# A change to a kernel

A Trainium2 kernel in raw Bass. Each change is traced through the code before it is run; then its result is given, and at the end why.

## The inputs

From the reference program:

~~~python
kernel_name = 'mk_conv_preact_d2_conv_nchw128_4916a9'
~~~

The reference program's inputs, by name, type and shape:

~~~text
x: float32 [8, 128, 256, 256]
L0_conv_w_c1: float32 [128, 512]
L0_conv_b_c1: float32 [128]
L0_conv_bn1_g: float32 [128]
L0_conv_bn1_b: float32 [128]
L0_conv_dw_w: float32 [128, 1, 3, 3]
L0_conv_dw_b: float32 [128]
L0_conv_gn_g: float32 [128]
L0_conv_gn_b: float32 [128]
L0_conv_pw1_w: float32 [128, 128]
L0_conv_pw1_b: float32 [128]
L0_conv_pw2_w: float32 [128, 128]
L0_conv_pw2_b: float32 [128]
L0_conv_w_c2: float32 [512, 128]
L0_conv_b_c2: float32 [512]
L0_conv_bn2_g: float32 [512]
L0_conv_bn2_b: float32 [512]
L1_conv_kernel: float32 [4, 4]
~~~

## The kernel

This version passes the check below. Parts that the changes do not touch are left out, as marked.

~~~python
import numpy as np
import concourse.bass as bass
from concourse import mybir
from contextlib import ExitStack
F32 = mybir.dt.float32
F32R = mybir.dt.float32r
BF16 = mybir.dt.bfloat16
ALU = mybir.AluOpType
ACT = mybir.ActivationFunctionType
AX = mybir.AxisListType
B, C, H, W = 8, 128, 256, 256
HW = H * W
H2, W2 = H // 2, W // 2
HW2 = H2 * W2
GRP = 4
NG = C // GRP
EPS = 1e-5
BANK = 512
TAPS = 9
BN_W = 6
V_BC1, V_BN1G, V_BN1B, V_DWB, V_GNG, V_GNB, V_PW1B, V_PW2B = range(8)
V_BC2, V_BN2G, V_BN2B, V_DWW = 8, 12, 16, 20
V_ALL = V_DWW + TAPS
K_ID = 0
K_G4 = K_ID + C
K_GM = K_G4 + C
K_TM = K_GM + NG
K_HM = K_TM + 4 * 128
K_H1 = K_HM + 2 * 4 * 128
K_ALL = K_H1 + W
HALO_ROWS = 3
Q_STEP = 32
HALO_P = 2 * Q_STEP + 4 * HALO_ROWS
# ... lines 34 to 54 left out
    def __init__(self, engine, semaphore, base=0):
        self.engine, self.semaphore, self.base, self.n = engine, semaphore, base, 0
    def link(self, instruction):
        self.n += 1
        instruction.then_inc(self.semaphore, 1)
        self.engine.wait_ge(self.semaphore, self.base + self.n)
def build(nc, x, vec, wc1, pw1, pw2, wc2, kern, halo_k, const, out):
    z_d = nc.dram_tensor("z_scratch", (C, B, HW2), F32, kind="Internal").ap()
    u_d = nc.dram_tensor("u_scratch", (C, B, HW2), F32, kind="Internal").ap()
    y_d = nc.dram_tensor("y_scratch", (B, C, H, W), F32, kind="Internal").ap()
    with ExitStack() as keep:
        def sbk(name, shape, dt=F32):
            return keep.enter_context(nc.sbuf_tensor(name, shape, dt))
        K = sbk("constants", [128, K_ALL])
        V = sbk("vectors", [128, V_ALL])
        KR = sbk("blur_taps", [128, 16])
        HK = sbk("blur_halo_taps", [128, 4])
# ... lines 72 to 85 left out
        sem = lambda name: keep.enter_context(nc.semaphore(name))
# ... lines 87 to 93 left out
ROWS1 = 16
CH1 = H // ROWS1
NS = 11
AGAIN = 6
LOADS = CH1 + AGAIN
LINKS1 = 5
def conv_position(load):
    return load - AGAIN
def phase_conv1(nc, kp, x, vec, wc1, kern, halo_k, const, z_d):
    K, V, n128 = kp["K"], kp["V"], kp["n128"]
    CW = ROWS1 * W
    ZW = CW // 4
    with ExitStack() as ctx:
        sb = lambda name, shape, dt=F32: ctx.enter_context(nc.sbuf_tensor(name, shape, dt))
        ps = lambda name, shape: ctx.enter_context(nc.psum_tensor(name, shape, F32))
        sem = kp["sem"]
        ring = sb("x_ring", [128, NS, CW])
        stats = sb("x_stats", [128, CH1 * CW // BANK, BN_W])
        w_ph = sb("w_phase", [128, 4, C])
        w_f = sb("w_folded", [128, 4, C])
# ... lines 114 to 139 left out
        s_evac = sem("z_evacuated")
        s_sq = sem("z_squared")
        s_zst = [sem(f"z_stored{i}") for i in range(2)]
        xv = x.rearrange("b c h w -> b c (h w)")
        block = ctx.enter_context(nc.Block())
        def chunk_of(load):
            return load if load < CH1 else load - CH1
        @block.sync
        def _(sp):
            n = 0
            for dst, src in ((K[:], const), (V[:], vec), (w_sub, wc1), (kp["KR"][:], kern),
                             (kp["HK"][:], halo_k)):
                sp.dma_start(dst, src).then_inc(s_const, 16)
            with sp.Fori(0, B) as b:
                for load in range(LOADS):
                    before = load - NS
                    if 0 <= before < AGAIN:
                        sp.wait_ge(s_stat, b * CH1 + before + 1)
                    elif before >= 0:
                        sp.wait_ge(s_conv, b * CH1 + CH1 + conv_position(before) + 1)
                    else:
                        sp.wait_ge(s_conv, b * CH1 + conv_position(load + NS) + 1)
                    c0 = chunk_of(load) * CW
                    sp.dma_start(ring[:, load % NS, :],
                                 xv[bass.ds(b, 1), :, c0:c0 + CW].rearrange("b c n -> c (b n)")
                                 ).then_inc(s_x[load % NS], 16)
        @block.gpsimd
        def _(pool):
            pool.memset(kp["neg_half"][:], -0.5).then_inc(s_set, 1)
            pool.memset(n128[:], 1.0 / C).then_inc(s_set, 1)
            pool.memset(kp["quarter"][:], 1.0 / GRP).then_inc(s_set, 1)
            pool.wait_ge(s_set, 3)
            with pool.Fori(0, B) as b:
                pool.wait_ge(s_ve, b + 1)
                nc.gpsimd.tensor_tensor(rs[:], ve[:], kp["neg_half"][:, 0:1], ALU.pow).then_inc(s_rs, 1)
        @block.vector
        def _(dve):
            dve.wait_ge(s_const, 16 * 5)
            pair = w_sub.rearrange("p (a b) o -> p a b o", b=2)
            nc.vector.tensor_tensor(t_ab[:, 0:2, :], pair[:, :, 0, :], pair[:, :, 1, :], ALU.add).then_inc(s_prep, 1)
            nc.vector.tensor_tensor(t_ab[:, 2:4, :], pair[:, :, 0, :], pair[:, :, 1, :], ALU.subtract).then_inc(s_prep, 1)
            dve.wait_ge(s_prep, 2)
            tp = t_ab.rearrange("p (a b) o -> p a b o", b=2)
            wp = w_ph[:].rearrange("p (a b) o -> p a b o", b=2)
            nc.vector.tensor_tensor(wp[:, :, 0, :], tp[:, :, 0, :], tp[:, :, 1, :], ALU.add).then_inc(s_prep, 1)
            nc.vector.tensor_tensor(wp[:, :, 1, :], tp[:, :, 0, :], tp[:, :, 1, :], ALU.subtract).then_inc(s_prep, 1)
            dve.wait_ge(s_prep, 4)
            nc.vector.tensor_scalar(w_ph[:], w_ph[:], 0.5, None, ALU.mult).then_inc(s_prep, 1)
            dve.wait_ge(s_prep, 5)
            with dve.Fori(0, B) as b:
                for c in range(CH1):
                    dve.wait_ge(s_x[c % NS], b * 32 + 16 * (c // NS + 1))
                    for k in range(CW // BANK):
                        ins = nc.vector.bn_stats(stats[:, c * (CW // BANK) + k, :],
                                                 ring[:, c % NS, k * BANK:(k + 1) * BANK])
                    ins.then_inc(s_stat, 1)
                dve.wait_ge(s_stat, b * CH1 + CH1)
                nc.vector.memset(waiter[:], 0.0)
                nc.vector.bn_aggr(mv[:], stats[:].rearrange("p a b -> p (a b)")).then_inc(s_mv, 1)
                dve.wait_ge(s_mv, b * 2 + 1)
                ch = Chain(dve, s_link, b * LINKS1)
                dve.wait_ge(s_avg, b * 2 + 1)
                ch.link(nc.vector.tensor_copy(kp["x_gmean"][:, bass.ds(b, 1)], small[:, 0:1]))
                ch.link(nc.vector.tensor_copy(kp["x_cmean"][:, bass.ds(b, 1)], mv[:, 0:1]))
                ch.link(nc.vector.tensor_tensor(d[:], mv[:, 0:1], small[:, 0:1], ALU.subtract))
                ch.link(nc.vector.scalar_tensor_tensor(d[:], d[:], d[:], mv[:, 1:2], ALU.mult, ALU.add))
                ch.link(nc.vector.tensor_copy(negb[:], small[:, 0:1]))
                nc.vector.tensor_copy(mv[:, 1:2], d[:]).then_inc(s_mv, 1)
                dve.wait_ge(s_avg, b * 2 + 2)
                nc.vector.tensor_scalar(ve[:], small[:, 1:2], EPS, None, ALU.add).then_inc(s_ve, 1)
                dve.wait_ge(s_rs, b + 1)
                nc.vector.tensor_scalar(w_f[:], w_ph[:], rs[:], None, ALU.mult).then_inc(s_fold, 1)
                dve.wait_ge(s_bmm, b + 1)
                dve.wait_ge(s_sq, b * CH1)
                nc.vector.tensor_scalar(bias[:], small[:, 2:3], -1.0, None, ALU.mult).then_inc(s_bias, 1)
                assert ch.n == LINKS1
        @block.tensor
        def _(pe):
            pe.sem_inc(s_conv, CH1)
            pe.wait_ge(s_const, 16 * 5)
            pe.wait_ge(s_set, 3)
            with pe.Fori(0, B) as b:
                pe.wait_ge(s_mv, b * 2 + 1)
                nc.tensor.matmul(small[:, 0:1], K[:, K_G4:K_G4 + C], mv[:, 0:1], start=True, stop=True).then_inc(s_avg, 1)
                pe.wait_ge(s_mv, b * 2 + 2)
                nc.tensor.matmul(small[:, 1:2], K[:, K_G4:K_G4 + C], mv[:, 1:2], start=True, stop=True).then_inc(s_avg, 1)
                pe.wait_ge(s_fold, b + 1)
                for p in range(4):
                    ins = nc.tensor.matmul(small[:, 2:3], w_f[:, p, :], negb[:], start=(p == 0), stop=(p == 3))
                ins.then_inc(s_bmm, 1)
                for q in range(CH1):
                    load = q + AGAIN
                    pe.wait_ge(s_x[load % NS], b * 32 + 16 * (load // NS + 1))
                    if q >= 3:
                        pe.wait_ge(s_sq, b * CH1 + q - 2)
                    else:
                        pe.wait_ge(s_sq, b * CH1)
                    px = ring[:, load % NS, :].rearrange("c (i a j e) -> c a e i j", a=2, e=2, j=W2)
                    for half in range(2):
                        rows = slice(half * 4, half * 4 + 4)
                        for p in range(4):
                            ins = nc.tensor.matmul(zp[q % 3][:, half * BANK:(half + 1) * BANK],
                                                   w_f[:, p, :], px[:, p // 2, p % 2, rows, :],
                                                   start=(p == 0), stop=(p == 3))
                    ins.then_inc(s_conv, 1)
        @block.scalar
        def _(act):
            zv = z_d.rearrange("c b n -> b c n")
            with act.Fori(0, B) as b:
                act.wait_ge(s_bias, b + 1)
                for q in range(CH1):
                    act.wait_ge(s_conv, b * CH1 + CH1 + q + 1)
                    act.wait_ge(s_zst[q % 2], b * 16 * (CH1 // 2) + 16 * (q // 2))
                    nc.scalar.activation(zt[:, q % 2, :], zp[q % 3][:], ACT.Identity, bias=bias[:],
                                         accum_out=kp["z_sum"][:, bass.ds(b * CH1 + q, 1)]).then_inc(s_evac, 1)
                    act.wait_ge(s_evac, b * CH1 + q + 1)
                    nc.scalar.activation(zp[q % 3][:], zp[q % 3][:], ACT.Square, bias=bias[:],
                                         accum_out=kp["z_sq"][:, bass.ds(b * CH1 + q, 1)]).then_inc(s_sq, 1)
                    chunk = chunk_of(q + AGAIN)
                    act.dma_start(zv[bass.ds(b, 1), :, chunk * ZW:(chunk + 1) * ZW].rearrange("b c n -> c (b n)"),
                                  zt[:, q % 2, :]).then_inc(s_zst[q % 2], 16)
            for i in range(2):
                act.wait_ge(s_zst[i], 16 * B * CH1 // 2)
R2 = BANK // W2
STEPS = H2 // R2
PE_TAPS = 5
LINKS_LN = 6
def phase_mix(nc, kp, pw1, pw2, z_d, u_d):
    K, V, n128, neg_half = kp["K"], kp["V"], kp["n128"], kp["neg_half"]
    gram = kp["gram"]
    DVE_TAPS = TAPS - PE_TAPS
    with ExitStack() as ctx:
        sb = lambda name, shape, dt=F32: ctx.enter_context(nc.sbuf_tensor(name, shape, dt))
        ps = lambda name, shape: ctx.enter_context(nc.psum_tensor(name, shape, F32))
        sem = kp["sem"]
        plane = sb("h_plane", [128, H2 + 2, W2 + 2])
        o_buf = sb("depthwise_out", [128, STEPS, BANK])
        z_in = sb("z_in", [128, 4, BANK])
        diag = sb("tap_diagonals", [128, PE_TAPS, C])
        w1 = sb("pw1_weights", [128, C])
        w1f = sb("pw1_folded", [128, C])
        w2 = sb("pw2_weights", [128, C])
# ... lines 282 to 299 left out
        s_lk = sem("vector_link2")
        s_lk_tap = sem("tap_link")
        s_lk_ln = sem("layer_norm_link")
        s_pow = sem("pow_wanted2")
# ... lines 304 to 316 left out
        s_p2 = sem("pw2_ready")
        s_u = sem("u_ready")
        s_tr = sem("u_transposed_psum")
        s_ut = sem("u_transposed_sbuf")
        s_gm = sem("gram_step_done")
        s_ust = [sem(f"u_stored{i}") for i in range(4)]
        zv = z_d.rearrange("c b n -> b c n")
        uv = u_d.rearrange("c b n -> b c n")
        block = ctx.enter_context(nc.Block())
        def tap(k, j):
            kh, kw = k // 3, k % 3
            return plane[:, j * R2 + kh:j * R2 + kh + R2, kw:kw + W2]
        def rows_of(j):
            return plane[:, 1 + j * R2:1 + (j + 1) * R2, 1:1 + W2]
        @block.sync
        def _(sp):
            sp.dma_start(w1[:], pw1).then_inc(s_w, 16)
            sp.dma_start(w2[:], pw2).then_inc(s_w, 16)
            with sp.Fori(0, B) as b:
                for j in range(STEPS):
                    sp.wait_ge(s_h, b * (STEPS + 1) + j + 1)
                    sp.dma_start(z_in[:, j % 4, :],
                                 zv[bass.ds(b, 1), :, j * BANK:(j + 1) * BANK].rearrange("b c n -> c (b n)")
                                 ).then_inc(s_z[j % 4], 16)
                for j in range(STEPS):
                    sp.wait_ge(s_u, b * STEPS + j + 1)
                    sp.dma_start(uv[bass.ds(b, 1), :, j * BANK:(j + 1) * BANK].rearrange("b c n -> c (b n)"),
                                 u_t[:, j % 4, :]).then_inc(s_ust[j % 4], 16)
            for i in range(4):
                sp.wait_ge(s_ust[i], 16 * B * STEPS // 4)
        @block.gpsimd
        def _(pool):
            pool.memset(plane[:].rearrange("p a b -> p (a b)"), 0.0).then_inc(s_zero, 1)
            pool.memset(u_tr[:, :, :, C:C + 1], 1.0).then_inc(s_zero, 1)
            pool.wait_ge(s_pow, 1)
            nc.gpsimd.tensor_tensor(t[:, 3:4], t[:, 2:3], neg_half[:, 0:1], ALU.pow).then_inc(s_rs, 1)
            with pool.Fori(0, B) as b:
                pool.wait_ge(s_pow, b + 2)
                nc.gpsimd.tensor_tensor(t[:, 3:4], t[:, 2:3], neg_half[:, 0:1], ALU.pow).then_inc(s_rs, 1)
        @block.vector
        def _(dve):
            N = float(B * HW2)
            lk = Chain(dve, s_lk)
            lk.link(nc.vector.memset(gram[:], 0.0))
            lk.link(nc.vector.reduce_sum(t[:, 0:1], kp["z_sum"][:], AX.X))
            lk.link(nc.vector.reduce_sum(t[:, 1:2], kp["z_sq"][:], AX.X))
            lk.link(nc.vector.tensor_scalar(t[:, 0:2], t[:, 0:2], 1.0 / N, None, ALU.mult))
            lk.link(nc.vector.tensor_tensor(t[:, 4:5], t[:, 0:1], t[:, 0:1], ALU.mult))
            lk.link(nc.vector.tensor_tensor(t[:, 4:5], t[:, 1:2], t[:, 4:5], ALU.subtract))
            nc.vector.tensor_scalar(t[:, 2:3], t[:, 4:5], EPS, None, ALU.add).then_inc(s_pow, 1)
            lk.link(nc.vector.tensor_tensor(t[:, 5:6], t[:, 0:1], V[:, V_BC1:V_BC1 + 1], ALU.add))
            lk.link(nc.vector.tensor_tensor(t[:, 6:7], V[:, V_BC1:V_BC1 + 1], t[:, 5:6], ALU.subtract))
            dve.wait_ge(s_rs, 1)
            lk.link(nc.vector.tensor_tensor(bn1_a[:], t[:, 3:4], V[:, V_BN1G:V_BN1G + 1], ALU.mult))
            nc.vector.scalar_tensor_tensor(bn1_d[:], t[:, 6:7], bn1_a[:], V[:, V_BN1B:V_BN1B + 1],
                                           ALU.mult, ALU.add).then_inc(s_bn1, 1)
            for k in range(PE_TAPS):
                nc.vector.tensor_scalar(diag[:, k, :], K[:, K_ID:K_ID + C], V[:, V_DWW + k:V_DWW + k + 1],
                                        None, ALU.mult).then_inc(s_bn1, 1)
            dve.wait_ge(s_w, 32)
            with dve.Fori(0, B) as b:
                taps = Chain(dve, s_lk_tap, b * STEPS * DVE_TAPS)
                for j in range(STEPS):
                    dve.wait_ge(s_dw, b * STEPS + j + 1)
                    for n, k in enumerate(range(PE_TAPS, TAPS)):
                        ins = nc.vector.scalar_tensor_tensor(
                            o_buf[:, j, :].rearrange("p (r c) -> p r c", c=W2), tap(k, j),
                            V[:, V_DWW + k:V_DWW + k + 1],
                            (dw_p[j % 2][:] if n == 0 else o_buf[:, j, :]).rearrange("p (r c) -> p r c", c=W2),
                            ALU.mult, ALU.add)
                        taps.link(ins)
                    nc.vector.bn_stats(bst[:, j, :], o_buf[:, j, :]).then_inc(s_o, 1)
                ln = Chain(dve, s_lk_ln, b * LINKS_LN)
                dve.wait_ge(s_o, (b + 1) * STEPS)
                nc.vector.memset(waiter[:], 0.0)
                ln.link(nc.vector.bn_aggr(mv[:], bst[:].rearrange("p a b -> p (a b)")))
                nc.vector.tensor_tensor(t[:, 0:1], mv[:, 0:1], V[:, V_DWB:V_DWB + 1], ALU.add).then_inc(s_lnm, 1)
                dve.wait_ge(s_lna, b * 2 + 1)
                dve.wait_ge(s_lnm, b * 2 + 1)
                ln.link(nc.vector.tensor_tensor(t[:, 4:5], t[:, 0:1], small[:, 0:1], ALU.subtract))
                ln.link(nc.vector.tensor_tensor(t[:, 5:6], V[:, V_DWB:V_DWB + 1], small[:, 0:1], ALU.subtract))
                nc.vector.scalar_tensor_tensor(t[:, 1:2], t[:, 4:5], t[:, 4:5], mv[:, 1:2],
                                               ALU.mult, ALU.add).then_inc(s_lnm, 1)
                dve.wait_ge(s_lna, b * 2 + 2)
                nc.vector.tensor_scalar(t[:, 2:3], small[:, 1:2], EPS, None, ALU.add).then_inc(s_pow, 1)
                dve.wait_ge(s_rs, b + 2)
                ln.link(nc.vector.tensor_tensor(t[:, 6:7], t[:, 3:4], V[:, V_GNG:V_GNG + 1], ALU.mult))
                ln.link(nc.vector.tensor_scalar(w1f[:], w1[:], t[:, 6:7], None, ALU.mult))
                nc.vector.scalar_tensor_tensor(t[:, 7:8], t[:, 5:6], t[:, 6:7], V[:, V_GNB:V_GNB + 1],
                                               ALU.mult, ALU.add).then_inc(s_ln, 1)
                dve.wait_ge(s_lnb, b + 1)
                nc.vector.tensor_tensor(b1[:], small[:, 2:3], V[:, V_PW1B:V_PW1B + 1], ALU.add).then_inc(s_b1, 1)
                for j in range(STEPS):
                    dve.wait_ge(s_p2, b * STEPS + j + 1)
                    dve.wait_ge(s_ust[j % 4], b * 16 * (STEPS // 4) + 16 * (j // 4))
                    if j >= 4:
                        dve.wait_ge(s_tr, b * STEPS + j - 3)
                    nc.vector.scalar_tensor_tensor(
                        u_t[:, j % 4, :].rearrange("p (r c) -> p r c", c=W2),
                        p2_p[:].rearrange("p (r c) -> p r c", c=W2), V[:, V_PW2B:V_PW2B + 1],
                        rows_of(j), ALU.add, ALU.add).then_inc(s_u, 1)
                dve.wait_ge(s_gm, (b + 1) * STEPS)
                ln.link(nc.vector.tensor_tensor(gram[:], gram[:], g_p[:, 0:C + 1], ALU.add))
                assert ln.n == LINKS_LN
        @block.tensor
        def _(pe):
            pe.wait_ge(s_bn1, 1 + PE_TAPS)
            pe.wait_ge(s_w, 32)
            pe.wait_ge(s_zero, 2)
            with pe.Fori(0, B) as b:
                for j in range(STEPS):
                    pe.wait_ge(s_h, 4 + b * (STEPS + 1) + j + 2)
                    if j >= 2:
                        pe.wait_ge(s_lk_tap, b * STEPS * DVE_TAPS + (j - 2) * DVE_TAPS + 1)
                    else:
                        pe.wait_ge(s_lk_tap, b * STEPS * DVE_TAPS)
                    for k in range(PE_TAPS):
                        ins = nc.tensor.matmul(dw_p[j % 2][:], diag[:, k, :], tap(k, j),
                                               start=(k == 0), stop=(k == PE_TAPS - 1))
                    ins.then_inc(s_dw, 1)
                pe.wait_ge(s_lnm, b * 2 + 1)
                nc.tensor.matmul(small[:, 0:1], n128[:], t[:, 0:1], start=True, stop=True).then_inc(s_lna, 1)
                pe.wait_ge(s_lnm, b * 2 + 2)
                nc.tensor.matmul(small[:, 1:2], n128[:], t[:, 1:2], start=True, stop=True).then_inc(s_lna, 1)
                pe.wait_ge(s_ln, b + 1)
                nc.tensor.matmul(small[:, 2:3], w1[:], t[:, 7:8], start=True, stop=True).then_inc(s_lnb, 1)
                def pw1_step(j):
                    if j >= 2:
                        pe.wait_ge(s_g1, b * STEPS + j - 1)
                    nc.tensor.matmul(p1_p[j % 2][:], w1f[:], o_buf[:, j, :], start=True, stop=True).then_inc(s_p1, 1)
                def pw2_step(j):
                    pe.wait_ge(s_g1, b * STEPS + j + 1)
                    pe.wait_ge(s_u, b * STEPS + j)
                    nc.tensor.matmul(p2_p[:], w2[:], v_t[:, j % 2, :], start=True, stop=True).then_inc(s_p2, 1)
                def transpose_step(j):
                    pe.wait_ge(s_u, b * STEPS + j + 1)
                    if j >= 2:
                        pe.wait_ge(s_ut, b * STEPS + j - 1)
                    for q in range(4):
                        ins = nc.tensor.transpose(tr_p[j % 2][:, q * C:(q + 1) * C],
                                                  u_t[:, j % 4, q * C:(q + 1) * C], K[:, K_ID:K_ID + C])
                    ins.then_inc(s_tr, 1)
                def gram_step(j):
                    pe.wait_ge(s_ut, b * STEPS + j + 1)
                    for q in range(4):
                        ins = nc.tensor.matmul(g_p[:, 0:C + 1], u_tr[:, j % 2, q, 0:C], u_tr[:, j % 2, q, :],
                                               start=(j == 0 and q == 0), stop=(j == STEPS - 1 and q == 3))
                    ins.then_inc(s_gm, 1)
                pw1_step(0)
                for j in range(STEPS + 2):
                    if j + 1 < STEPS:
                        pw1_step(j + 1)
                    if j < STEPS:
                        pw2_step(j)
                    if 1 <= j <= STEPS:
                        transpose_step(j - 1)
                    if j >= 2:
                        gram_step(j - 2)
        @block.scalar
        def _(act):
            act.sem_inc(s_h, 4)
            act.wait_ge(s_bn1, 1)
            act.wait_ge(s_zero, 2)
            with act.Fori(0, B) as b:
                act.wait_ge(s_u, b * STEPS)
                for j in range(STEPS):
                    act.wait_ge(s_z[j % 4], b * 16 * (STEPS // 4) + 16 * (j // 4 + 1))
                    nc.scalar.activation(rows_of(j), z_in[:, j % 4, :].rearrange("p (r c) -> p r c", c=W2),
                                         ACT.Gelu, scale=bn1_a[:], bias=bn1_d[:]).then_inc(s_h, 1)
                act.wait_ge(s_h, 4 + b * (STEPS + 1) + STEPS)
                act.sem_inc(s_h, 1)
                act.wait_ge(s_b1, b + 1)
                def evacuate(j):
                    act.wait_ge(s_tr, b * STEPS + j + 1)
                    if j >= 2:
                        act.wait_ge(s_gm, b * STEPS + j - 1)
                    nc.scalar.activation(u_tr[:, j % 2, :, 0:C], tr_p[j % 2][:].rearrange("p (q c) -> p q c", c=C),
                                         ACT.Copy).then_inc(s_ut, 1)
                for j in range(STEPS):
                    act.wait_ge(s_p1, b * STEPS + j + 1)
                    if j >= 2:
                        act.wait_ge(s_p2, b * STEPS + j - 1)
                    nc.scalar.activation(v_t[:, j % 2, :], p1_p[j % 2][:], ACT.Gelu, bias=b1[:]).then_inc(s_g1, 1)
                    if j >= 1:
                        evacuate(j - 1)
                evacuate(STEPS - 1)
ROWS3 = 16
UNITS3 = H // ROWS3
UW = ROWS3 * W // 4
def phase_conv2(nc, kp, wc2, x, u_d, y_d):
    K, V, neg_half, gram = kp["K"], kp["V"], kp["neg_half"], kp["gram"]
    bn2_a, bn2_d = kp["bn2_a"], kp["bn2_d"]
    with ExitStack() as ctx:
        sb = lambda name, shape, dt=F32: ctx.enter_context(nc.sbuf_tensor(name, shape, dt))
        ps = lambda name, shape: ctx.enter_context(nc.psum_tensor(name, shape, F32))
# ... lines 512 to 530 left out
        s_rs = sem("rstd_ready3")
        s_bn2 = sem("bn2_ready")
        s_x = [sem(f"x_in{i}") for i in range(4)]
        s_u = [sem(f"u_in_loaded{i}") for i in range(4)]
        s_mm = sem("conv2_half_done")
        s_ge = sem("gelu2_half_done")
        s_bf = sem("pair_sums_done")
        s_half = sem("residual_added")
        s_y = sem("y_ready")
        s_sq = sem("y_squared")
        s_yst = [sem(f"y_stored{i}") for i in range(4)]
        uv = u_d.rearrange("c b n -> b c n")
        xv = x.rearrange("b c h w -> b c (h w)")
        yv = y_d.rearrange("b c h w -> b c (h w)")
        XW = ROWS3 * W
        block = ctx.enter_context(nc.Block())
        @block.sync
        def _(sp):
            sp.dma_start(w[:], wc2).then_inc(s_w, 16)
            with sp.Fori(0, B) as b:
                for k in range(UNITS3):
                    i = k % 4
                    sp.wait_ge(s_mm, b * 2 * UNITS3 + 2 * k + 2)
                    sp.dma_start(u_t[:, i, :], uv[bass.ds(b, 1), :, k * UW:(k + 1) * UW].rearrange("b c n -> c (b n)")
                                 ).then_inc(s_u[i], 16)
                    sp.wait_ge(s_yst[i], b * 16 * (UNITS3 // 4) + 16 * (k // 4))
                    sp.dma_start(x_t[:, i, :], xv[bass.ds(b, 1), :, k * XW:(k + 1) * XW].rearrange("b c n -> c (b n)")
                                 ).then_inc(s_x[i], 16)
        @block.gpsimd
        def _(pool):
            pool.wait_ge(s_v, 5)
            nc.gpsimd.tensor_tensor(t4[:, 2, :], t4[:, 1, :], neg_half[:, 0:4], ALU.pow).then_inc(s_rs, 1)
            pool.sem_inc(s_bf, 2)
            with pool.Fori(0, B) as b:
                for k in range(UNITS3):
                    pool.wait_ge(s_ge, b * 2 * UNITS3 + 2 * k + 4)
                    pool.wait_ge(s_y, b * UNITS3 + k + 1)
                    gp = g_t[:, k % 2].rearrange("p (a b) n -> p a b n", b=2)
                    nc.gpsimd.tensor_tensor(s_t[:, k % 2, 0:2, :], gp[:, :, 0, :], gp[:, :, 1, :], ALU.add)
                    nc.gpsimd.tensor_tensor(s_t[:, k % 2, 2:4, :], gp[:, :, 0, :], gp[:, :, 1, :],
                                            ALU.subtract).then_inc(s_bf, 1)
        @block.vector
        def _(dve):
            N = float(B * HW2)
            lk = Chain(dve, s_lk)
            dve.sem_inc(s_y, 2)
            lk.link(nc.vector.memset(ones[:], 1.0))
            lk.link(nc.vector.tensor_scalar(neg_gm[:], kp["x_gmean"][:], -1.0, None, ALU.mult))
            nc.vector.tensor_scalar(mean_u[:], gram[:, C:C + 1], 1.0 / N, None, ALU.mult).then_inc(s_v, 1)
            dve.wait_ge(s_p, 1)
            nc.vector.tensor_copy(mean_row[:], cp[0][0:1, 0, 0:C]).then_inc(s_v, 1)
            dve.wait_ge(s_p, 2)
            nc.vector.scalar_tensor_tensor(cov[:], gram[:, 0:C], 1.0 / N, cp[0][:, 1, 0:C],
                                           ALU.mult, ALU.subtract).then_inc(s_v, 1)
            dve.wait_ge(s_p, 3)
            nc.vector.tensor_tensor(prod[:], w[:], cp[0][:, 2, :], ALU.mult).then_inc(s_v, 1)
            dve.wait_ge(s_p, 4)
            b2 = V[:, V_BC2:V_BC2 + 4]
            lk.link(nc.vector.tensor_tensor(t4[:, 0, :], cp[0][:, 3, 0:4], b2, ALU.add))
            nc.vector.tensor_scalar(t4[:, 1, :], cp[0][:, 3, 4:8], EPS, None, ALU.add).then_inc(s_v, 1)
            lk.link(nc.vector.tensor_tensor(t4[:, 3, :], b2, t4[:, 0, :], ALU.subtract))
            dve.wait_ge(s_rs, 1)
            lk.link(nc.vector.tensor_tensor(bn2_a[:], t4[:, 2, :], V[:, V_BN2G:V_BN2G + 4], ALU.mult))
            lk.link(nc.vector.tensor_tensor(t4[:, 4, :], t4[:, 3, :], bn2_a[:], ALU.mult))
            nc.vector.tensor_tensor(bn2_d[:], t4[:, 4, :], V[:, V_BN2B:V_BN2B + 4], ALU.add).then_inc(s_bn2, 1)
            with dve.Fori(0, B) as b:
                for k in range(UNITS3):
                    i = k % 4
                    dve.wait_ge(s_bf, b * UNITS3 + k + 3)
                    dve.wait_ge(s_x[i], b * 16 * (UNITS3 // 4) + 16 * (k // 4 + 1))
                    xp = x_t[:, i, :].rearrange("c (i a j e) -> c a e i j", a=2, e=2, j=W2)
                    sums = s_t[:, k % 2].rearrange("c s (i j) -> c s i j", j=W2)
                    for a in range(2):
                        for e in range(2):
                            ins = nc.vector.scalar_tensor_tensor(xp[:, a, e], sums[:, 2 * a], 0.5, xp[:, a, e],
                                                                 ALU.mult, ALU.add)
                    ins.then_inc(s_half, 1)
                    dve.wait_ge(s_half, b * UNITS3 + k + 1)
                    for a in range(2):
                        for e in range(2):
                            ins = nc.vector.scalar_tensor_tensor(xp[:, a, e], sums[:, 2 * a + 1], (0.5, -0.5)[e],
                                                                 xp[:, a, e], ALU.mult, ALU.add)
                    ins.then_inc(s_y, 1)
        @block.tensor
        def _(pe):
            pe.sem_inc(s_mm, 8)
            pe.wait_ge(s_w, 16)
            pe.wait_ge(s_v, 1)
            nc.tensor.matmul(cp[0][0:1, 0, 0:C], mean_u[:], K[:, K_ID:K_ID + C], start=True, stop=True).then_inc(s_p, 1)
            pe.wait_ge(s_v, 2)
            nc.tensor.matmul(cp[0][:, 1, 0:C], mean_row[:], mean_row[:], start=True, stop=True).then_inc(s_p, 1)
            pe.wait_ge(s_v, 3)
            nc.tensor.matmul(cp[0][:, 2, :], cov[:], w[:], start=True, stop=True).then_inc(s_p, 1)
            pe.wait_ge(s_v, 4)
            for s in range(4):
                nc.tensor.matmul(cp[0][:, 3, s:s + 1], w[:, s * C:(s + 1) * C], mean_u[:], start=True, stop=True)
                ins = nc.tensor.matmul(cp[0][:, 3, 4 + s:5 + s], prod[:, s * C:(s + 1) * C], ones[:], start=True, stop=True)
            ins.then_inc(s_p, 1)
            pe.wait_ge(s_bn2, 1)
            with pe.Fori(0, B) as b:
                for k in range(UNITS3):
                    i = k % 4
                    pe.wait_ge(s_u[i], b * 16 * (UNITS3 // 4) + 16 * (k // 4 + 1))
                    for h in range(2):
                        pe.wait_ge(s_ge, b * 2 * UNITS3 + 2 * k + h + 1)
                        for s in range(4):
                            ins = nc.tensor.matmul(cp[h][:, s, :], w[:, s * C:(s + 1) * C],
                                                   u_t[:, i, h * BANK:(h + 1) * BANK], start=True, stop=True)
                        ins.then_inc(s_mm, 1)
        @block.scalar
        def _(act):
            act.sem_inc(s_ge, 2)
            act.wait_ge(s_bn2, 1)
            with act.Fori(0, B) as b:
                def finish(k):
                    i = k % 4
                    act.wait_ge(s_y, b * UNITS3 + k + 3)
                    nc.scalar.activation(junk[:], x_t[:, i, :], ACT.Square, bias=neg_gm[:, bass.ds(b, 1)],
                                         accum_out=kp["y_sq"][:, bass.ds(b, 1), k]).then_inc(s_sq, 1)
                    act.wait_ge(s_sq, b * UNITS3 + k + 1)
                    act.dma_start(yv[bass.ds(b, 1), :, k * XW:(k + 1) * XW].rearrange("b c n -> c (b n)"),
                                  x_t[:, i, :]).then_inc(s_yst[i], 16)
                for k in range(UNITS3):
                    act.wait_ge(s_bf, b * UNITS3 + k + 1)
                    for h in range(2):
                        act.wait_ge(s_mm, b * 2 * UNITS3 + 2 * k + h + 9)
                        for s in range(4):
                            more = {"accum_out": kp["ll_sum"][:, bass.ds(b, 1), 2 * k + h]} if s == 0 else {}
                            ins = nc.scalar.activation(g_t[:, k % 2, s, h * BANK:(h + 1) * BANK], cp[h][:, s, :],
                                                       ACT.Gelu, scale=bn2_a[:, s:s + 1], bias=bn2_d[:, s:s + 1], **more)
                        ins.then_inc(s_ge, 1)
                    if k >= 1:
                        finish(k - 1)
                finish(UNITS3 - 1)
            for i in range(4):
                act.wait_ge(s_yst[i], 16 * B * UNITS3 // 4)
PADW = W + 4
BODY4 = 8
UNITS4 = B * NG
HCH = 16
def phase_blur(nc, kp, y_d, out):
    K, neg_half = kp["K"], kp["neg_half"]
    nm_b, rs_b = kp["nm_b"], kp["rs_b"]
    LAST = UNITS4 // BODY4 - 1
    with ExitStack() as ctx:
        sb = lambda name, shape, dt=F32: ctx.enter_context(nc.sbuf_tensor(name, shape, dt))
        ps = lambda name, shape: ctx.enter_context(nc.psum_tensor(name, shape, F32))
        sem = kp["sem"]
        band = sb("band", [128, 4, 128])
        band_hi = sb("band_hi", [128, 4, 128], F32R)
        band_lo = sb("band_lo", [128, 4, 128], F32R)
        cross = sb("cross", [128, 2, 128])
        cross_r = sb("cross_parts", [128, 2, 128], F32R)
        one_img = sb("ones_padded", [128, PADW])
        field = sb("blurred_ones", [128, 2, W])
# ... lines 686 to 708 left out
        s_o = sem("out_half_ready")
        s_st = [sem(f"out_stored{i}") for i in range(2)]
        yv = y_d.rearrange("b c h w -> (b c) h w")
        ov = out.rearrange("b c h w -> (b c) h w")
        block = ctx.enter_context(nc.Block())
        def load(sp, n, slot):
            for t in range(2):
                sp.dma_start(y_t[:, slot, t], yv[bass.ds(n * GRP, GRP), t * 128:(t + 1) * 128, :].rearrange(
                    "c p w -> p c w")).then_inc(s_in[slot], 16)
        def load_halo(sp, q, slot):
            for part in range(3):
                for kw in range(4):
                    lo, hi = max(0, 2 - kw), min(W, W + 2 - kw)
                    p0 = part * Q_STEP + kw * HALO_ROWS
                    sp.dma_start(halo[p0:p0 + HALO_ROWS, slot, :, lo:hi],
                                 yv[bass.ds(q * HCH, HCH), 126:126 + HALO_ROWS, lo + kw - 2:hi + kw - 2].rearrange(
                                     "c p w -> p c w")).then_inc(s_hin[slot], 16)
        @block.sync
        def _(sp):
            for n in range(4):
                load(sp, n, n)
            sp.wait_ge(s_set, 4)
            load_halo(sp, 0, 0)
            load_halo(sp, 1, 1)
            def body(it, last):
                for i in range(BODY4):
                    n = it * BODY4 + i
                    sp.wait_ge(s_o, n * 2 + 2)
                    for t in range(2):
                        sp.dma_start(ov[bass.ds(n * GRP, GRP), t * 128:(t + 1) * 128, :].rearrange("c p w -> p c w"),
                                     o_t[:, i % 2, t]).then_inc(s_st[i % 2], 16)
                    if not (last and i >= 4):
                        load(sp, n + 4, i % 4)
                    if i % 4 == 1 and not last:
                        sp.wait_ge(s_hlo, it * 2 + i // 4 + 1)
                        load_halo(sp, it * 2 + i // 4 + 2, i // 4)
            with sp.Fori(0, LAST) as it:
                body(it, False)
            body(LAST, True)
            for i in range(2):
                sp.wait_ge(s_st[i], 32 * UNITS4 // 2)
        @block.gpsimd
        def _(pool):
            pool.memset(y_hi[:].bitcast(F32), 0.0).then_inc(s_set, 1)
            pool.memset(y_lo[:].bitcast(F32), 0.0).then_inc(s_set, 1)
            pool.memset(halo[:], 0.0).then_inc(s_set, 1)
            pool.memset(one_img[:], 0.0).then_inc(s_set, 1)
            pool.wait_ge(s_set, 4)
            pool.memset(one_img[:, 2:2 + W], 1.0).then_inc(s_set, 1)
            pool.wait_ge(s_v, 3)
            nc.gpsimd.tensor_tensor(st[:, 6, :], st[:, 5, :], neg_half[:, 0:B], ALU.pow).then_inc(s_rs, 1)
            def halo_rest(q, slot):
                pool.wait_ge(s_hhi, q + 1)
                part = slice(Q_STEP, Q_STEP + 4 * HALO_ROWS)
                nc.gpsimd.tensor_tensor(halo_r[part, slot], halo[part, slot], halo_r[part, slot].bitcast(F32),
                                        ALU.subtract).then_inc(s_hlo, 1)
                pool.wait_ge(s_hlo, q + 1)
            pool.wait_ge(s_rs, 1)
            halo_rest(0, 0)
            def body(it, last):
                for i in range(BODY4):
                    pool.wait_ge(s_hi, it * BODY4 + i + 1)
                    nc.gpsimd.tensor_tensor(
                        y_lo[:, i % 2, :, 2:2 + W], y_t[:, i % 4].rearrange("p t c w -> p (t c) w"),
                        y_hi[:, i % 2, :, 2:2 + W].bitcast(F32), ALU.subtract).then_inc(s_lo, 1)
                    if i % 4 == 2 and not (last and i > 4):
                        pool.wait_ge(s_lo, it * BODY4 + i + 1)
                        halo_rest(it * 2 + i // 4 + 1, (i // 4 + 1) % 2)
            with pool.Fori(0, LAST) as it:
                body(it, False)
            body(LAST, True)
        @block.scalar
        def _(act):
            def split_halo(loaded, slot):
                act.wait_ge(s_hin[slot], loaded)
                nc.scalar.activation(halo_r[:, slot], halo[:, slot], ACT.Copy).then_inc(s_hhi, 1)
            act.wait_ge(s_set, 3)
            split_halo(12 * 16, 0)
            def body(it, last):
                for i in range(BODY4):
                    n = it * BODY4 + i
                    act.wait_ge(s_in[i % 4], it * 64 + 32 * (i // 4 + 1))
                    act.wait_ge(s_mm, n * 2 + 6)
                    nc.scalar.activation(y_hi[:, i % 2, :, 2:2 + W], y_t[:, i % 4].rearrange("p t c w -> p (t c) w"),
                                         ACT.Copy).then_inc(s_hi, 1)
                    if i % 4 == 2 and not (last and i > 4):
                        nxt = i // 4 + 1
                        split_halo((it + nxt // 2 + 1) * (12 * 16), nxt % 2)
            with act.Fori(0, LAST) as it:
                body(it, False)
            body(LAST, True)
        @block.vector
        def _(dve):
            lk = Chain(dve, s_lk)
            NCH = float(HW)
# ... lines 804 to 825 left out
            for kw in range(4):
                for kh in range(4):
                    mask = K[:, K_TM + kh * 128:K_TM + (kh + 1) * 128]
                    scalar = kp["KR"][:, kh * 4 + kw:kh * 4 + kw + 1]
                    if kh == 0:
                        lk.link(nc.vector.tensor_scalar(band[:, kw, :], mask, scalar, None, ALU.mult))
                    else:
                        lk.link(nc.vector.scalar_tensor_tensor(band[:, kw, :], mask, scalar, band[:, kw, :],
                                                               ALU.mult, ALU.add))
            for t in range(2):
                for kh in range(4):
                    mask = K[:, K_HM + (t * 4 + kh) * 128:K_HM + (t * 4 + kh + 1) * 128]
                    scalar = kp["HK"][:, kh:kh + 1]
                    if kh == 0:
                        lk.link(nc.vector.tensor_scalar(cross[:, t, :], mask, scalar, None, ALU.mult))
                    else:
                        lk.link(nc.vector.scalar_tensor_tensor(cross[:, t, :], mask, scalar, cross[:, t, :],
                                                               ALU.mult, ALU.add))
            lk.link(nc.vector.tensor_copy(band_hi[:], band[:]))
            lk.link(nc.vector.tensor_tensor(band_lo[:], band[:], band_hi[:].bitcast(F32), ALU.subtract))
            lk.link(nc.vector.tensor_copy(cross_r[:], cross[:]))
            third = slice(2 * Q_STEP, 3 * Q_STEP)
            nc.vector.tensor_tensor(cross_r[third], cross[third], cross_r[third].bitcast(F32),
                                    ALU.subtract).then_inc(s_v, 1)
            dve.wait_ge(s_p, 3)
            for t in range(2):
                ins = nc.vector.tensor_copy(field[:, t, :], yp[1 + t][:, 0, :])
            ins.then_inc(s_ready, 1)
            dve.wait_ge(s_ready, 1)
            def body(it, last):
                for i in range(BODY4):
                    n = it * BODY4 + i
                    col = n
                    for t in range(2):
                        dve.wait_ge(s_mm, n * 2 + t + 9)
                        if t == 0:
                            dve.wait_ge(s_st[i % 2], it * (32 * BODY4 // 2) + 32 * (i // 2))
                        res = o_t[:, i % 2, t]
                        nc.vector.scalar_tensor_tensor(
                            res, field[:, t:t + 1, :].to_broadcast([128, GRP, W]),
                            nm_b[:].rearrange("p b g -> p (b g)")[:, bass.ds(col, 1)],
                            yp[2 * (i % 2) + t][:], ALU.mult, ALU.add).then_inc(s_ev, 1)
                        dve.wait_ge(s_ev, n * 2 + t + 5)
                        nc.vector.scalar_tensor_tensor(
                            res, res, rs_b[:].rearrange("p b g -> p (b g)")[:, bass.ds(col, 1)],
                            y_t[:, i % 4, t], ALU.mult, ALU.add).then_inc(s_o, 1)
            with dve.Fori(0, LAST) as it:
                body(it, False)
            body(LAST, True)
        @block.tensor
        def _(pe):
            pe.sem_inc(s_mm, 8)
            small = yp[0][:].rearrange("p c w -> p (c w)")
            pe.wait_ge(s_v, 2)
            nc.tensor.matmul(small[:, 0:2 * B], K[:, K_G4:K_G4 + C], st[:, 2:4, :].rearrange("p a b -> p (a b)"),
                             start=True, stop=True).then_inc(s_p, 1)
            pe.wait_ge(s_v, 4)
            nc.tensor.matmul(small[:, 512:512 + 2 * B * NG], kp["quarter"][:], spread[:].rearrange("p j b g -> p (j b g)"),
                             start=True, stop=True).then_inc(s_p, 1)
            pe.wait_ge(s_v, 5)
            pe.wait_ge(s_set, 5)
            for t in range(2):
                for kw in range(4):
                    nc.tensor.matmul(yp[1 + t][:, 0, :], band[:, kw, :], one_img[:, kw:kw + W],
                                     start=(kw == 0), stop=False)
                ins = nc.tensor.matmul(yp[1 + t][:, 0, :], cross[0:4 * HALO_ROWS, t, :],
                                       K[0:4 * HALO_ROWS, K_H1:K_H1 + W], start=False, stop=True)
            ins.then_inc(s_p, 1)
            pe.sem_inc(s_ev, 4)
            pe.wait_ge(s_ready, 1)
            def body(it, last):
                for i in range(BODY4):
                    n = it * BODY4 + i
                    pe.wait_ge(s_lo, n + 1)
                    if i % 4 == 0:
                        pe.wait_ge(s_hlo, it * 2 + i // 4 + 1)
                    for t in range(2):
                        pe.wait_ge(s_ev, n * 2 + t + 1)
                        dst = [yp[2 * (i % 2) + t][:, 2 * c:2 * c + 2, :] for c in range(2)]
                        src = lambda y, c, kw: y[:, i % 2, t * GRP + 2 * c:t * GRP + 2 * c + 2, kw:kw + W]
                        for kw in range(4):
                            for wt, y in ((band_hi, y_hi), (band_hi, y_lo), (band_lo, y_hi)):
                                for c in range(2):
                                    nc.tensor.matmul(dst[c], wt[:, kw, :], src(y, c, kw),
                                                     start=(kw == 0 and wt is band_hi and y is y_hi), stop=False)
                        for c in range(2):
                            ch = (i % 4) * GRP + 2 * c
                            ins = nc.tensor.matmul(dst[c], cross_r[0:HALO_P, t, :],
                                                   halo_r[:, i // 4, ch:ch + 2, :], start=False, stop=True)
                        ins.then_inc(s_mm, 1)
            with pe.Fori(0, LAST) as it:
                body(it, False)
            body(LAST, True)
def kernel(x, L0_conv_w_c1, L0_conv_b_c1, L0_conv_bn1_g, L0_conv_bn1_b, L0_conv_dw_w, L0_conv_dw_b,
# ... lines 920 to 923 left out
    def a(v):
        return np.asarray(v)
    def halo_taps():
        taps = a(L1_conv_kernel)[::-1, ::-1]
        rows = np.zeros((128, 4), np.float32)
        for q in range(3):
            for kw in range(4):
                for r in range(HALO_ROWS):
                    rows[q * Q_STEP + kw * HALO_ROWS + r] = taps[:, kw]
        return rows
# ... lines 934 to 951 left out
    args = [nc.dram_tensor(k, v.shape, mybir.dt.from_np(v.dtype), kind="ExternalInput").ap()
            for k, v in arrays.items()]
    out = nc.dram_tensor("out", (B, C, H, W), F32, kind="ExternalOutput").ap()
# ... lines 955 to 958 left out
~~~

## The check

Each version is built for the chip and then run in the instruction-level simulator with its race detector on. The run must end, and the outputs must be finite and agree with the reference within bounds. A version can fail by a data race, a semaphore race, a deadlock, NaN or inf, wrong values, a read of memory that it has not written, or a refusal by the build. The simulator fills memory that was never written with NaN and refuses most reads of bytes that still belong to an earlier tile.

## Change 1, to the kernel above

~~~diff
--- before.py
+++ after.py
@@ -210,7 +210,7 @@
                 dve.wait_ge(s_rs, b + 1)
                 nc.vector.tensor_scalar(w_f[:], w_ph[:], rs[:], None, ALU.mult).then_inc(s_fold, 1)
                 dve.wait_ge(s_bmm, b + 1)
-                dve.wait_ge(s_sq, b * CH1)
+                dve.wait_ge(s_sq, b * CH1 + 3)
                 nc.vector.tensor_scalar(bias[:], small[:, 2:3], -1.0, None, ALU.mult).then_inc(s_bias, 1)
                 assert ch.n == LINKS1
         @block.tensor
@@ -230,10 +230,7 @@
                 for q in range(CH1):
                     load = q + AGAIN
                     pe.wait_ge(s_x[load % NS], b * 32 + 16 * (load // NS + 1))
-                    if q >= 3:
-                        pe.wait_ge(s_sq, b * CH1 + q - 2)
-                    else:
-                        pe.wait_ge(s_sq, b * CH1)
+                    pe.wait_ge(s_sq, b * CH1 + max(q, 2) + 1)
                     px = ring[:, load % NS, :].rearrange("c (i a j e) -> c a e i j", a=2, e=2, j=W2)
                     for half in range(2):
                         rows = slice(half * 4, half * 4 + 4)
@@ -245,11 +242,14 @@
         @block.scalar
         def _(act):
             zv = z_d.rearrange("c b n -> b c n")
+            act.sem_inc(s_sq, 3)
+            for i in range(2):
+                act.sem_inc(s_zst[i], 16)
             with act.Fori(0, B) as b:
                 act.wait_ge(s_bias, b + 1)
                 for q in range(CH1):
                     act.wait_ge(s_conv, b * CH1 + CH1 + q + 1)
-                    act.wait_ge(s_zst[q % 2], b * 16 * (CH1 // 2) + 16 * (q // 2))
+                    act.wait_ge(s_zst[q % 2], b * 16 * (CH1 // 2) + 16 * (q // 2 + 1))
                     nc.scalar.activation(zt[:, q % 2, :], zp[q % 3][:], ACT.Identity, bias=bias[:],
                                          accum_out=kp["z_sum"][:, bass.ds(b * CH1 + q, 1)]).then_inc(s_evac, 1)
                     act.wait_ge(s_evac, b * CH1 + q + 1)
@@ -259,7 +259,7 @@
                     act.dma_start(zv[bass.ds(b, 1), :, chunk * ZW:(chunk + 1) * ZW].rearrange("b c n -> c (b n)"),
                                   zt[:, q % 2, :]).then_inc(s_zst[q % 2], 16)
             for i in range(2):
-                act.wait_ge(s_zst[i], 16 * B * CH1 // 2)
+                act.wait_ge(s_zst[i], 16 + 16 * B * CH1 // 2)
 R2 = BANK // W2
 STEPS = H2 // R2
 PE_TAPS = 5
@@ -343,7 +343,7 @@
                     sp.dma_start(uv[bass.ds(b, 1), :, j * BANK:(j + 1) * BANK].rearrange("b c n -> c (b n)"),
                                  u_t[:, j % 4, :]).then_inc(s_ust[j % 4], 16)
             for i in range(4):
-                sp.wait_ge(s_ust[i], 16 * B * STEPS // 4)
+                sp.wait_ge(s_ust[i], 16 + 16 * B * STEPS // 4)
         @block.gpsimd
         def _(pool):
             pool.memset(plane[:].rearrange("p a b -> p (a b)"), 0.0).then_inc(s_zero, 1)
@@ -374,6 +374,8 @@
                 nc.vector.tensor_scalar(diag[:, k, :], K[:, K_ID:K_ID + C], V[:, V_DWW + k:V_DWW + k + 1],
                                         None, ALU.mult).then_inc(s_bn1, 1)
             dve.wait_ge(s_w, 32)
+            for i in range(4):
+                dve.sem_inc(s_ust[i], 16)
             with dve.Fori(0, B) as b:
                 taps = Chain(dve, s_lk_tap, b * STEPS * DVE_TAPS)
                 for j in range(STEPS):
@@ -408,7 +410,7 @@
                 nc.vector.tensor_tensor(b1[:], small[:, 2:3], V[:, V_PW1B:V_PW1B + 1], ALU.add).then_inc(s_b1, 1)
                 for j in range(STEPS):
                     dve.wait_ge(s_p2, b * STEPS + j + 1)
-                    dve.wait_ge(s_ust[j % 4], b * 16 * (STEPS // 4) + 16 * (j // 4))
+                    dve.wait_ge(s_ust[j % 4], b * 16 * (STEPS // 4) + 16 * (j // 4 + 1))
                     if j >= 4:
                         dve.wait_ge(s_tr, b * STEPS + j - 3)
                     nc.vector.scalar_tensor_tensor(
@@ -428,8 +430,6 @@
                     pe.wait_ge(s_h, 4 + b * (STEPS + 1) + j + 2)
                     if j >= 2:
                         pe.wait_ge(s_lk_tap, b * STEPS * DVE_TAPS + (j - 2) * DVE_TAPS + 1)
-                    else:
-                        pe.wait_ge(s_lk_tap, b * STEPS * DVE_TAPS)
                     for k in range(PE_TAPS):
                         ins = nc.tensor.matmul(dw_p[j % 2][:], diag[:, k, :], tap(k, j),
                                                start=(k == 0), stop=(k == PE_TAPS - 1))
@@ -446,7 +446,8 @@
                     nc.tensor.matmul(p1_p[j % 2][:], w1f[:], o_buf[:, j, :], start=True, stop=True).then_inc(s_p1, 1)
                 def pw2_step(j):
                     pe.wait_ge(s_g1, b * STEPS + j + 1)
-                    pe.wait_ge(s_u, b * STEPS + j)
+                    if j >= 1:
+                        pe.wait_ge(s_u, b * STEPS + j)
                     nc.tensor.matmul(p2_p[:], w2[:], v_t[:, j % 2, :], start=True, stop=True).then_inc(s_p2, 1)
                 def transpose_step(j):
                     pe.wait_ge(s_u, b * STEPS + j + 1)
@@ -478,7 +479,6 @@
             act.wait_ge(s_bn1, 1)
             act.wait_ge(s_zero, 2)
             with act.Fori(0, B) as b:
-                act.wait_ge(s_u, b * STEPS)
                 for j in range(STEPS):
                     act.wait_ge(s_z[j % 4], b * 16 * (STEPS // 4) + 16 * (j // 4 + 1))
                     nc.scalar.activation(rows_of(j), z_in[:, j % 4, :].rearrange("p (r c) -> p r c", c=W2),
@@ -547,13 +547,15 @@
         @block.sync
         def _(sp):
             sp.dma_start(w[:], wc2).then_inc(s_w, 16)
+            for i in range(4):
+                sp.sem_inc(s_yst[i], 16)
             with sp.Fori(0, B) as b:
                 for k in range(UNITS3):
                     i = k % 4
                     sp.wait_ge(s_mm, b * 2 * UNITS3 + 2 * k + 2)
                     sp.dma_start(u_t[:, i, :], uv[bass.ds(b, 1), :, k * UW:(k + 1) * UW].rearrange("b c n -> c (b n)")
                                  ).then_inc(s_u[i], 16)
-                    sp.wait_ge(s_yst[i], b * 16 * (UNITS3 // 4) + 16 * (k // 4))
+                    sp.wait_ge(s_yst[i], b * 16 * (UNITS3 // 4) + 16 * (k // 4 + 1))
                     sp.dma_start(x_t[:, i, :], xv[bass.ds(b, 1), :, k * XW:(k + 1) * XW].rearrange("b c n -> c (b n)")
                                  ).then_inc(s_x[i], 16)
         @block.gpsimd
@@ -663,7 +665,7 @@
                         finish(k - 1)
                 finish(UNITS3 - 1)
             for i in range(4):
-                act.wait_ge(s_yst[i], 16 * B * UNITS3 // 4)
+                act.wait_ge(s_yst[i], 16 + 16 * B * UNITS3 // 4)
 PADW = W + 4
 BODY4 = 8
 UNITS4 = B * NG
@@ -746,7 +748,7 @@
                 body(it, False)
             body(LAST, True)
             for i in range(2):
-                sp.wait_ge(s_st[i], 32 * UNITS4 // 2)
+                sp.wait_ge(s_st[i], 32 + 32 * UNITS4 // 2)
         @block.gpsimd
         def _(pool):
             pool.memset(y_hi[:].bitcast(F32), 0.0).then_inc(s_set, 1)
@@ -852,6 +854,8 @@
                 ins = nc.vector.tensor_copy(field[:, t, :], yp[1 + t][:, 0, :])
             ins.then_inc(s_ready, 1)
             dve.wait_ge(s_ready, 1)
+            for i in range(2):
+                dve.sem_inc(s_st[i], 32)
             def body(it, last):
                 for i in range(BODY4):
                     n = it * BODY4 + i
@@ -859,7 +863,7 @@
                     for t in range(2):
                         dve.wait_ge(s_mm, n * 2 + t + 9)
                         if t == 0:
-                            dve.wait_ge(s_st[i % 2], it * (32 * BODY4 // 2) + 32 * (i // 2))
+                            dve.wait_ge(s_st[i % 2], it * (32 * BODY4 // 2) + 32 * (i // 2 + 1))
                         res = o_t[:, i % 2, t]
                         nc.vector.scalar_tensor_tensor(
                             res, field[:, t:t + 1, :].to_broadcast([128, GRP, W]),
~~~

### Trace

**Step 1. Hunks in order.**
- conv1 DVE: the wait on `s_sq` before `bias` goes from `b*CH1` to `b*CH1 + 3`.
- conv1 PE: two branches on `s_sq` become `b*CH1 + max(q, 2) + 1`. This touches the banks of `zp[q % 3]`.
- conv1 ACT: `act.sem_inc(s_sq, 3)` and `act.sem_inc(s_zst[i], 16)` are added, the `s_zst` wait rises by 16, and so does the final wait.
- mix SP: the final `s_ust` wait rises by 16.
- mix DVE: `dve.sem_inc(s_ust[i], 16)` is added, and the `u_t` slot wait rises by 16.
- mix PE: the `s_lk_tap` wait for j < 2 is removed (`dw_p`). The `s_u` wait in `pw2_step(0)` is removed (`p2_p`).
- mix ACT: `act.wait_ge(s_u, b * STEPS)` is removed (`plane`).
- conv2: SP adds 16 to each `s_yst[i]`. Its `x_t` slot wait and ACT's final wait rise by 16.
- blur: DVE adds 32 to each `s_st[i]`. Its `o_t` wait and SP's final wait rise by 32.

**Step 2. `s_sq` counts.** Here CH1 = 16. ACT adds 3 before its loop, then one per square.
- At b=0, q=0, 1 and 2 all wait for 3, which the prime meets. q=3 waits for 4, which is the prime plus the square of chunk 0, the last reader of `zp[0]`. q=15 waits for 16, 13 squares, so chunk 12 is done, and 12 % 3 = 0 = 15 % 3.
- At b=1, q=0 waits for 19, which is 3+16, so all squares of image 0 are done. q=3 waits for 20, the square of chunk 0 in image 1. This matches the old values shifted by 3.
- At b=7, q=15 waits for 112+16=128, which is 125 squares. Image 7's chunk 12 is square number 112+13=125.

The counts are right on every trip.

**Step 3. Can `s_sq` deadlock or be met by a different increment?** DVE waits for 3 at b=0 before `bias`, and ACT waits for `s_bias` inside its loop. The prime stands ahead of that wait in ACT's stream, so it is issued without anyone's help. The first square follows `s_bias >= 1`, which follows DVE's wait for 3. Only the prime can therefore meet that wait. At b=1 DVE waits for 19, the total after all 16 squares, and ACT cannot add more before `s_bias >= 2`. No cycle and no ambiguity.

**Step 4. `s_zst`.** The slot is q % 2.
- At b=0, q=0 and q=1 wait for 16, the prime. q=2 waits for 32, the prime plus the store of q=0. q=14 waits for 128, the prime plus seven stores.
- At b=1, q=0 waits for 128+16=144, the prime plus eight stores.
- The final wait is 16+16·8·16/2 = 1040, the prime plus 64 stores per slot (1024).

Could two stores in flight fill each other's count? The Trainium skill's DMA page warns that two in-flight DMAs on one semaphore make a partial count misleading. Here the next store on a slot follows the wait for the previous store's full count, since `activation` into `zt[:, q % 2, :]` sits between them. Each threshold needs every increment issued so far, so partial counts cannot meet it.

**Step 5. Is a primed DMA semaphore legal?** The same page says of a DMA semaphore that it is dedicated, "must be 0 at first DMA use", and that waits are for multiples of 16. After this change `s_zst`, `s_ust`, `s_yst` and `s_st` stand at 16 or 32 at their first DMA. The waits remain multiples of 16. The stated arithmetic is additive: each engine posts a +1, and HWDGE's sequencer writes the remaining 16 − k. An offset of 16 does not change what the full count means. The printed lines contain no check on the initial value, so this remains a doubt about the builder or simulator; nothing printed turns it into a failure.

**Step 6. `s_ust`.** R2 = 512/128 = 4 and STEPS = 32.
- At b=0, j=0..3 wait for 16. j=4 waits for 32, the store of j=0. j=31 waits for 128, the prime plus seven stores on slot 3.
- At b=1, j=0 waits for 144, the prime plus eight.
- The end is 16+1024, met by 64 stores per slot.

Is the prime ordered before SP's stores? SP stores only after `s_u >= 1`, and that increment comes from a DVE instruction behind the `sem_inc` lines and behind DVE's own wait for 16. It is ordered for slots 0 to 3 alike. The prime is a sequencer operation, and that is harmless because it announces no data.

**Step 7. Removed `act.wait_ge(s_u, b * STEPS)`.** Question: can ACT overwrite `plane` for image b+1 while DVE still reads `rows_of(31)` of image b? ACT's last work in image b is `evacuate(STEPS - 1)`, which waits for `s_tr >= b*32 + 32`. That increment is attached to the transpose of `transpose_step(31)`, which follows `pe.wait_ge(s_u, b * STEPS + 31 + 1)`. The DVE instruction that supplies it is the reader of `rows_of(31)`, and earlier DVE readers, the taps included, precede it through chained waits. PE's tap matmuls precede its transposes in program order, and matmuls complete in order. At b=0 the removed wait was for 0. The `evacuate` wait on `s_tr` carries the order.

**Step 8. Removed `s_lk_tap` wait for j < 2.** In image b+1 PE writes `dw_p[0]` and `dw_p[1]`, last read by DVE's first taps of j=30 and j=31 in image b. Before leaving image b, PE has waited in `transpose_step(31)` for `s_u >= b*32+32`. DVE reaches those `s_u` increments only after all `taps.link` waits of the image. The reads are therefore complete. For j=2, PE waits for b·128+1, the first tap of step 0 in that image; DVE_TAPS = 4, so 32·4 = 128 per image is consistent.

**Step 9. Removed `s_u` wait in `pw2_step(0)`.** `p2_p` is read last by DVE's j=31 instruction, which carries `s_u`. PE's `transpose_step(31)` waited for it before the next image. Within the image, j=1 still waits for b·32+1. No bank overlap arises.

**Step 10. `s_yst`.** UNITS3 = 16.
- At b=0, k=0..3 wait for 16, added by SP itself earlier. k=4 waits for 32, the store of unit 0, and k=15 for 64, the prime plus three stores.
- At b=1, k=0 waits for 64+16=80, the prime plus four stores.
- The last wait is 16+512=528, 32 stores per slot.

ACT's first store on slot i needs `s_y`, which needs DVE's `s_x[i]` wait, which needs SP's load behind its `s_yst[i]` wait. The prime is ordered before the first DMA increment.

**Step 11. `s_st`.** BODY4 = 8, with two stores of 16 per unit.
- At it=0, i=0 and 1 wait for 32; i=2 waits for 64, both halves of i=0; i=7 for 128.
- At it=1, i=0 waits for 128+32=160, the prime plus four units.
- The end is 32+4096=4128.

SP's first store follows `s_o >= 2`, from DVE behind the prime. A wait for 32 at i=1 is on `s_st[1]`, a separate semaphore. The two stores of one unit share a count, but the next wait needs all 32.

**Step 12. New instructions' neighbours.** The primes sit before loops and touch no memory. The DVE prime in blur follows `dve.wait_ge(s_ready, 1)` and precedes every `s_st` wait. Lines 34–54, 87–93 and 686–708, and parts of build and kernel, are left out. Every semaphore used here existed already.

**Step 13. Weighing.** Every changed count includes its prime on first, middle and last trips, including the end waits. The riskiest new access is ACT's write to `plane` at the start of image b+1 without its own `s_u` wait. It is closed by `act.wait_ge(s_tr, b * STEPS + j + 1)` in `evacuate(STEPS - 1)` together with PE's `s_u` wait. What remains is the rule about a DMA semaphore being 0 at first use, which might be enforced unseen. The forecast is a pass.

Verdict before the run: it passes the check (chance of passing: 83 in 100).

### Result

The version passed the check.

## Why change 1 passed

A near version failed with a data race:

~~~text
PsumBankConflict: PSUM bank conflict (core 0): PE WRITE(z_psum0) and the earlier Activation WRITE(z_psum0) both use PSUM bank 0, partitions 0-31, and nothing orders them: the earlier instruction is Activation instruction #47 and engine PE is only synchronized with Activation instructions through #41.
Prior Instruction I-1032 : ACT Activation out=[dt.float32@z_psum0_set:[[1024, 128], [1, 1024]], dt.float32@z_sq_set:R[Activation_tmp_1030][[128, 128], [1, 1]]] in=[dt.float32@z_psum0_set:[[1024, 128], [1, 1024]], dt.float32@z_bias_set:[[1, 128], [1, 1]], 1, 0] func=ActivationFunctionType.Square  update:S[z_squared]++1
[cut]
~~~

From that version to this one:

~~~diff
--- before.py
+++ after.py
@@ -231,5 +231,5 @@
                     load = q + AGAIN
                     pe.wait_ge(s_x[load % NS], b * 32 + 16 * (load // NS + 1))
-                    pe.wait_ge(s_sq, b * CH1 + q + 1)
+                    pe.wait_ge(s_sq, b * CH1 + max(q, 2) + 1)
                     px = ring[:, load % NS, :].rearrange("c (i a j e) -> c a e i j", a=2, e=2, j=W2)
                     for half in range(2):
~~~

The tightest place is PE's first chunk of each image. Since 15 % 3 = 0, chunk q=0 of image b overwrites `zp[0]`, last written by the Square of chunk 15 of image b-1. That Square brings `s_sq` to 16b+3: the prime of 3 plus 16b squares. `pe.wait_ge(s_sq, b * CH1 + max(q, 2) + 1)` asks for exactly 16b+3 at q=0.

The near version's `q + 1` asks for 16b+1, which is 16b-2 squares, so chunk 13 is the last one covered. DVE's wait before `bias` does not help, because PE waits for `s_fold`, issued earlier, and never for `s_bias`. At q=1 it asks for 15 squares at b=1, and `zp[1]` needs 14; q=2 asks for all 16. Only q=0 lacks cover.

The message agrees: Activation #47 is a Square on `z_psum0`, while PE is synchronized through #41. Counting two activations and one store per chunk, Square q is #3q+2: #47 is chunk 15 and #41 is chunk 13. This numbering is inferred, but both values fit.

The deciding rule, that two engines need an order on one PSUM bank and quadrant, comes from the message and the Trainium skill's PSUM page. The counts come from the code.

The trace in hindsight. The forecast was right. Step 2 decided it: at b=1, q=0 waits for 19, all 16 squares of image 0 plus the prime. It did not name chunk 15 as the last user of `zp[0]` across the image edge, though its count covers it, and step 13 named `plane` as the riskiest access instead.

Recounted, the thresholds in steps 2, 4, 6, 8, 10 and 11 hold, including the end waits 1040, 1040, 528 and 4128. 

Step 5's doubt is settled for the checker only, and for these semaphores, raised by SP's and ACT's DMAs: it accepts them standing at 16 or 32 at first use. The skill's DMA page says such a semaphore must be 0 at first DMA use, and the pass settles nothing about the chip there.

To carry over. When slot-reuse waits are rewritten around a primed count, recount the first chunks of the second loop trip against the last user of each slot; where the trip length is not a multiple of the ring depth (16 chunks, 3 slots), the formula that fits the middle can be short at the wrap.
